# A change to a kernel

A Trainium2 kernel in raw Bass. Each change is traced through the code before it is run; then its result is given, and at the end why.

## The inputs

From the reference program:

~~~python
kernel_name = 'mk_seq_postln_d1_jaxref_r8_39df27'
_drawn_inputs = setup_inputs
def setup_inputs(seed: int=0):
    np.random.seed(seed)
    _w = jnp.asarray
    def _L0_attn_setup():
        import jax, jax.numpy as jnp
        import numpy as np
        D_MODEL = 128
        NUM_HEADS = 16
        D_K = D_MODEL // NUM_HEADS
        ROPE_THETA = 10000.0
        def _apply_rope(t):
            S, dk = (t.shape[-2], t.shape[-1])
            inv_freq = 1.0 / ROPE_THETA ** (jnp.arange(0, dk, 2) / dk)
            angles = jnp.outer(jnp.arange(S), inv_freq)
            cos = jnp.repeat(jnp.cos(angles), 2, axis=-1).astype(t.dtype)
            sin = jnp.repeat(jnp.sin(angles), 2, axis=-1).astype(t.dtype)
            t_even = t[..., 0::2]
            t_odd = t[..., 1::2]
            t_rot = jnp.stack([-t_odd, t_even], axis=-1).reshape(t.shape)
            return t * cos + t_rot * sin
        key = jax.random.key(seed)
        kx, kq, kk, kv, ko = jax.random.split(key, 5)
        B, S = (4, 256)
        std = (2.0 / (D_MODEL + D_MODEL)) ** 0.5
        def w(k):
            return jax.random.truncated_normal(k, -3.0, 3.0, (D_MODEL, D_MODEL), jnp.float32) * std
        return {'x': jax.random.normal(kx, (B, S, D_MODEL), jnp.float32), 'Wq': w(kq), 'Wk': w(kk), 'Wv': w(kv), 'Wo': w(ko)}
    _L0_attn_in = _L0_attn_setup()
    def _L0_ffn_setup():
        import jax, jax.numpy as jnp
        import numpy as np
        B, S, H, E, F = (2, 256, 128, 8, 512)
        key = jax.random.key(seed)
        k1, k2, k3, k4 = jax.random.split(key, 4)
        h = jax.random.normal(k1, (B, S, H), dtype=jnp.float32)
        Wr = jax.random.normal(k2, (H, E), dtype=jnp.float32) / np.sqrt(H)
        W1 = jax.random.normal(k3, (E, H, F), dtype=jnp.float32) / np.sqrt(H)
        W2 = jax.random.normal(k4, (E, F, H), dtype=jnp.float32) / np.sqrt(F)
        return {'h': h, 'Wr': Wr, 'W1': W1, 'W2': W2}
    _L0_ffn_in = _L0_ffn_setup()
    _d = {'L0_attn_x': _L0_attn_in['x'], 'L0_attn_Wq': _L0_attn_in['Wq'], 'L0_attn_Wk': _L0_attn_in['Wk'], 'L0_attn_Wv': _L0_attn_in['Wv'], 'L0_attn_Wo': _L0_attn_in['Wo'], 'L0_ffn_Wr': _L0_ffn_in['Wr'], 'L0_ffn_W1': _L0_ffn_in['W1'], 'L0_ffn_W2': _L0_ffn_in['W2']}
    _x0 = _d['L0_attn_x']
    _d['L0_attn_x'] = jax.random.normal(jax.random.fold_in(jax.random.key(seed), 1), (4, 1024, 128), dtype=_x0.dtype)
    del _x0
    return _d
def setup_inputs(seed=0):
    import zlib
    import numpy as np
    out = dict(_drawn_inputs(seed))
    spreads = {}
    factors = {}
    for name, (base, spread) in spreads.items():
        noise = np.random.default_rng([zlib.crc32(name.encode()), seed]).standard_normal(out[name].shape)
        drawn = base * np.exp(spread * noise) if base else spread * noise
        out[name] = jnp.asarray(drawn.astype(out[name].dtype))
    for name, factor in factors.items():
        out[name] = (out[name] * factor).astype(out[name].dtype)
    return out
~~~

## The kernel

This version passes the check below. Parts that the changes do not touch are left out, as marked.

~~~python
from contextlib import ExitStack
import numpy as np
import concourse.bass as bass
from concourse import mybir
# ... lines 5 to 10 stand in the diff
P = 128
D = 128
H = 16
DK = D // H
G = 4
# ... lines 16 to 22 stand in the diff
    out = []
    for half in range(2):
        for j in range(4 * half + 4):
            w = 512 - max(0, P * j - 512 * half)
            out += [(half, j, (0, 1, 2, 3))] if w <= 256 else [(half, j, (0, 1)), (half, j, (2, 3))]
    return out
# ... lines 29 to 40 stand in the diff
NE, NM = len(E_ITEMS), len(M_ITEMS)
M_HALF = sum(1 for m in M_ITEMS if m[0] == 0)
E_HALF = sum(1 for e in E_ITEMS if e[0] == 0)
DIAGONAL = [j >= 4 * half for half, j, _ in E_ITEMS]
PV_GROUPS = sorted({(half, j) for half, j, _ in E_ITEMS})
PV_LAST = [max(n for n, e in enumerate(E_ITEMS) if e[:2] == g) for g in PV_GROUPS]
GROUP_OF = [PV_GROUPS.index(e[:2]) for e in E_ITEMS]
PV_PARTS = [1 if j == 0 else GROUP_OF.count(n) for n, (_, j) in enumerate(PV_GROUPS)]
NPV = len(PV_GROUPS)
# ... lines 50 to 63 stand in the diff
        share = sum(e_work[start:e + 1]) / sum(e_work[start:])
        while n < len(maxima) and sum(m_work[:n + 1]) <= share * sum(m_work) + 1:
            steps.append(maxima[n])
# ... lines 67 to 70 left out
def output_steps(db, g, first):
    before = {} if first else {2: [("C", *unit_before(db, g), 1)], 4: [("N", *unit_before(db, g), 1)]}
# ... lines 73 to 75 left out
        before[1] = [("MT", db, g, 1)]
# ... lines 77 to 82 left out
        for e, steps in plan.items():
            out[e] = out.get(e, []) + steps
    return out
# ... lines 86 to 94 stand in the diff
    choice = [one("R", i) for i in range(CHOICE_STEPS)]
    rank = [one("K", i) for i in range(RANK_STEPS)]
    scatter = [one("S", t) for t in range(16)]
# ... lines 98 to 107 left out
    steps = steps + [("D", 0, 0, i) for i in range(-sum(x[0] in IN_SLOT for x in steps) % SLOTS)]
# ... lines 109 to 119 left out
def units_0_1():
    end0, end1 = ending(0)
    own = {6: [("SK", 1, 3, 0)], 8: laid(3)}
# ... lines 123 to 130 stand in the diff
    steps += first[:M_HALF + LEAD]
    steps += frame(1, 0, first[M_HALF + LEAD:], extra, stop=E_HALF)
    steps += second[:3] + [("MT", 1, 0, 1)] + second[3:LEAD]
# ... lines 134 to 139 left out
    one = lambda kind, m=0: (kind, 0, 0, m)
# ... lines 141 to 144 left out
def build(nc, x, Wq, Wk, Wv, Wo, Wr, W1, W2, cos, sin, out):
    B, S, _ = x.shape
    E, _, F = W1.shape
    NT = S // P
    FC = F // P
    T = B * NT
    NTILES = 2 * T + E
    REGION = (T + 1) * P
# ... lines 153 to 156 left out
    before, n_before = steps_before()
# ... lines 158 to 161 left out
    with ctx:
        def sb(name, shape, dt=F32):
            return ctx.enter_context(nc.sbuf_tensor(name, shape, dt))
        def sem(name):
            return ctx.enter_context(nc.semaphore(name))
        slot = [ctx.enter_context(nc.psum_tensor(f"slot{i}", [P, 2, 512], F32)) for i in range(SLOTS)]
        opsum = [ctx.enter_context(nc.psum_tensor(f"opsum{i}", [P, 512], F32)) for i in range(2)]
        ident = sb("ident", [P, P])
        identb = sb("identb", [P, P], BF16)
        maskb = sb("maskb", [P, P], BF16)
        before_b = sb("before_b", [P, P], BF16)
        onesb = sb("onesb", [P, P], BF16)
        neg_half = sb("neg_half", [P, NT])
        blank = sb("blank", [P, NTILES - 2 * T + E, DW])
        counts = sb("counts", [P, NTILES], mybir.dt.int32)
# ... lines 177 to 183 left out
        run = sb("run", [P, NT + 1, E])
        stat = sb("stat", [P, 4, NT])
# ... lines 186 to 192 stand in the diff
        wq, wk, wv, wo = (sb(n, [P, D]) for n in ("wq", "wk", "wv", "wo"))
        wqr, wkr = sb("wqr", [P, D]), sb("wkr", [P, D])
        cosT, sinT = sb("cosT", [P, S]), sb("sinT", [P, S])
        xT = sb("xT", [P, S])
        tcos, tsin = sb("tcos", [P, S]), sb("tsin", [P, S])
# ... lines 198 to 215 stand in the diff
        attn = sb("attn", [P, NT, D])
        attnT = tcos
        res = rest[:, :].rearrange("p (t d) -> p t d", t=NT)
        sq = rope.rearrange("p (t d) -> p t d", t=NT)
        rt = [sb(f"rt{i}", [P, NT, E]) for i in range(5)]
        cntb = sb("cntb", [P, NT, E], BF16)
# ... lines 222 to 237 stand in the diff
        wrot = sem("wrot")
        filled = [sem(f"filled{i}") for i in range(SLOTS)]
        left = [sem(f"left{i}") for i in range(SLOTS)]
        vaug_done = sem("vaug_done")
# ... lines 242 to 248 stand in the diff
        osb_done = sem("osb_done")
        dve_chain = sem("dve_chain")
        dve_recip = sem("dve_recip")
        max_chain = sem("max_chain")
# ... lines 253 to 268 left out
        rt_exp = sem("rt_exp")
        scattered = sem("scattered")
# ... lines 271 to 276 stand in the diff
        block = phase.enter_context(nc.Block())
        def sections(eng, do):
            do(-1, before)
            with eng.Fori(0, B - 1) as b:
                do(b, body)
            do(B - 1, tail)
        def slot_of(b, n):
            if isinstance(b, int) and b < 0:
                return n % SLOTS, n // SLOTS
            return n % SLOTS, n_before // SLOTS + n // SLOTS + b * (n_body // SLOTS)
        def taken(eng, b, steps, kind, db, g, m):
            n = next(x[4] for x in steps if x[:4] == (kind, db, g, m))
            s, used = slot_of(b, n)
            eng.wait_ge(left[s], used + 1)
        def place(heads, h, w):
            return h % 2, (h // 2) * w if len(heads) == G else 0
# ... lines 293 to 304 left out
        def layer_norm(dve, k, y, sq, m):
# ... lines 306 to 310 left out
            elif m == 1:
                v.tensor_scalar(stat[:, 1, :], stat[:, 0, :], 1.0 / D, None, ALU.mult).then_inc(dve_chain, 1)
            elif m == 2:
                v.tensor_tensor(y, y, bc(stat[:, 1, :]), ALU.subtract).then_inc(dve_chain, 1)
# ... lines 315 to 317 left out
            elif m == 4:
                dve.wait_ge(dve_chain, 4 * k + 4)
                v.tensor_scalar(stat[:, 0, :], stat[:, 2, :], 1.0 / D, EPS, ALU.mult, ALU.add).then_inc(ln_var, 1)
            else:
# ... lines 322 to 334 stand in the diff
            xv = x.rearrange("b (t p) d -> p (b t) d", p=P)
            sp.dma_start(xall[:, 0:NT, :], xv[:, 0:NT, :]).then_inc(x_in, 16)
            for dst, src in ((wq, Wq), (wk, Wk), (wv, Wv), (wo, Wo), (cosT, cos), (sinT, sin)):
                sp.dma_start(dst[:, :], src).then_inc(w_in, 16)
            sp.dma_start(xall[:, NT:, :], xv[:, NT:, :]).then_inc(x_rest_in, 16)
# ... lines 340 to 365 stand in the diff
                sp.dma_start(x_rows[E * REGION + P * t:E * REGION + P * (t + 1), :], blank[:, E + t, :]).then_inc(spare_in, 16)
            def section(b, steps):
                for kind, db, g, m, n in steps:
                    if kind == "SQ":
# ... lines 370 to 381 stand in the diff
            sections(sp, section)
            sp.wait_ge(table_done, N_TABLE)
            for e in range(E):
                row = sp.value_load(tinfo[0:1, 2, e:e + 1], min_val=REGION * e, max_val=REGION * e + T * P)
                sp.dma_start(x_rows[bass.ds(row, P), :], blank[:, e, :]).then_inc(tails_in, 16)
        @block.tensor
        def _(pe):
            pe.sem_inc(pv_done, 1)
            pe.wait_ge(ident_done, 2)
            pe.wait_ge(x_in, 16)
            def pv_group(b, steps, db, g, n, part):
                half, j = PV_GROUPS[n]
                u = NG * (b + db) + g
                w = width(half, j)
                first, last = (0, w) if PV_PARTS[n] == 1 else (w // 2, w) if part == 0 else (0, w // 2)
# ... lines 397 to 412 left out
            def fill(b, steps, kind, db, g, m, n):
# ... lines 414 to 418 left out
                if kind == "P" and m == 0:
                    for t in range(NT):
# ... lines 421 to 423 left out
                        mm = nc.tensor.transpose(at(t), src, ident[:, :])
                elif kind == "P":
# ... lines 426 to 429 left out
                    if m < 5:
                        w = (wq, wqr, wk, wkr)[m - 1]
                        for c in range(2):
                            mm = nc.tensor.matmul(ps[:, c, :], w[:, :], xT[:, 512 * c:512 * c + 512],
                                                  start=True, stop=True)
                    else:
                        for t in range(NT):
# ... lines 437 to 471 stand in the diff
                    for t in range(4):
                        mm = nc.tensor.transpose(ps[:, 0, P * t:P * t + P], osb[:, m, P * t:P * t + P], ident[:, :])
                elif kind == "AT":
                    taken(pe, b, steps, "N", 0, NG - 1, 1)
                    for t in range(NT):
                        mm = nc.tensor.transpose(at(t), attn[:, t, :], ident[:, :])
                elif kind == "XT":
                    pe.wait_ge(x1_done, b + 1)
                    for t in range(NT):
                        mm = nc.tensor.transpose(at(t), x1[0][:, t, 0:D], ident[:, :])
                elif kind == "LG":
                    taken(pe, b, steps, "XT", 0, 0, 0)
                    pe.wait_ge(wr_in, 16)
                    for t in range(NT):
                        mm = nc.tensor.matmul(ps[:, 0, E * t:E * t + E], attnT[:, P * t:P * t + P], wr[:, :],
# ... lines 487 to 527 left out
        def _(act):
            act.sem_inc(osb_done, 2)
            def section(b, steps):
                for kind, db, g, m, n in steps:
# ... lines 532 to 536 left out
                    if kind == "P" and m == 5:
# ... lines 538 to 540 left out
                        nc.scalar.activation(vraw[:, :, :].rearrange("p a c -> p (a c)"), flat,
                                             ACT.Copy).then_inc(left[s], 1)
                    if kind == "E":
                        half, j, heads = E_ITEMS[m]
                        if not (steps is before and g == 0 and m < RING):
                            e = m - RING
                            act.wait_ge(pv_done, 2 + NPV * (NG * (b + db) + g + e // NE) + GROUP_OF[e % NE])
                        act.wait_ge(filled[s], used + 1)
                        wide = width(half, j) * len(heads) // 2
                        nc.scalar.activation(probs[m % RING][:, :, 0:wide], slot[s][:, :, 0:wide], ACT.Exp,
                                             scale=SCALE).then_inc(left[s], 1)
# ... lines 552 to 561 stand in the diff
                    if kind == "XT":
                        act.wait_ge(x1_done, b + 1)
                        nc.scalar.activation(x1[1][:, :, 0:D], x1[0][:, :, 0:D], ACT.Copy).then_inc(x1_twin, 1)
                    if kind in ("AT", "XT"):
                        act.wait_ge(filled[s], used + 1)
                        nc.scalar.activation(attnT[:, :], flat, ACT.Copy).then_inc(left[s], 1)
# ... lines 568 to 579 stand in the diff
                pair = w[:, :].rearrange("p (c two) -> p c two", two=2)
# ... lines 581 to 583 left out
            def section(b, steps):
                for kind, db, g, m, n in steps:
                    s, used = slot_of(b, n)
                    ps = slot[s]
                    flat = ps[:, :, :].rearrange("p a c -> p (a c)")
                    if kind == "P" and 1 <= m < 5:
# ... lines 590 to 596 stand in the diff
                            nc.vector.tensor_tensor(tsin[:, :], flat, sinT[:, :], ALU.mult).then_inc(left[s], 1)
# ... lines 598 to 629 stand in the diff
                        view = ps[:, 0, :].rearrange("p (t h c) -> p t h c", t=4, h=G)
                        nc.vector.reciprocal(rsum[:, m, :, :], view[:, :, :, DK]).then_inc(dve_recip, 1)
                        dve.wait_ge(dve_recip, 2 * u + m + 1)
                        nc.vector.tensor_tensor(
                            attn[:, 4 * m:4 * m + 4, G * DK * g:G * DK * (g + 1)].rearrange("p t (h c) -> p t h c", h=G),
                            view[:, :, :, 0:DK], rsum[:, m, :, :].unsqueeze(3).to_broadcast([P, 4, G, DK]),
                            ALU.mult).then_inc(left[s], 1)
                    if kind == "O":
                        dve.wait_ge(filled[s], used + 1)
# ... lines 639 to 659 left out
                    if kind == "CT":
                        dve.wait_ge(filled[s], used + 1)
                        nc.vector.tensor_copy(before_it[:, :, :, :].rearrange("p w t e -> p (w t e)"),
                                              ps[:, 0, 0:2 * NT * E]).then_inc(left[s], 1)
# ... lines 664 to 667 left out
                    if kind == "X":
                        dve.wait_ge(x_rest_in, 16)
                        dve.wait_ge(vaug_done, NG * (b + 1))
                        settled()
                        nc.vector.tensor_copy(xnext[:, :, :], xall[:, tokens(b + 1), :]).then_inc(xnext_done, 1)
# ... lines 673 to 678 stand in the diff
                return s_.unsqueeze(2).to_broadcast([P, s_.shape[1], E])
# ... lines 680 to 784 left out
            dve.wait_ge(rt_chain, RT * B)
            dve.wait_ge(x1_kept, B)
            tables(dve)
        @block.gpsimd
        def _(pool):
            pool.sem_inc(x1_free, 1)
            nc.gpsimd.memset(ident[:, :], 0.0).then_inc(ident_done, 1)
            pool.wait_ge(ident_done, 1)
# ... lines 793 to 800 stand in the diff
                                    pattern=[[-1, P]], channel_multiplier=1).then_inc(consts, 1)
            pool.wait_ge(ident_done, 2)
            nc.gpsimd.tensor_copy(identb[:, :], ident[:, :]).then_inc(consts, 1)
            nc.gpsimd.memset(neg_half[:, :], -0.5).then_inc(consts, 1)
            nc.gpsimd.memset(blank[:, :, :], 0.0).then_inc(consts, 1)
            nc.gpsimd.memset(onesb[:, :], 1.0).then_inc(consts, 1)
            nc.gpsimd.memset(before_b[:, :], 1.0).then_inc(consts, 1)
            nc.gpsimd.iota(counts[:, :], [[1, NTILES]], base=0, channel_multiplier=0).then_inc(consts, 1)
            nc.gpsimd.iota(y_row[:, :, :], [[T * P, 2], [P, NT]], base=0, channel_multiplier=1).then_inc(consts, 1)
            pool.wait_ge(consts, 9)
            nc.gpsimd.iota(blank[:, :, D].bitcast(U32), [[P, NTILES - 2 * T + E]], base=2 * T * P,
                           channel_multiplier=1).then_inc(consts, 1)
            nc.gpsimd.affine_select(out=before_b[:, :], in_=before_b[:, :], compare_op=ALU.is_gt, fill=0.0, base=0,
                                    pattern=[[1, P]], channel_multiplier=-1).then_inc(consts, 1)
            nc.gpsimd.tensor_copy(tile_no[:, :], counts[:, :]).then_inc(consts, 1)
            nc.gpsimd.tensor_copy(y_of[:, :, :], y_row[:, :, :]).then_inc(consts, 1)
            pool.wait_ge(consts, 13)
            nc.gpsimd.tensor_scalar(first_rows[:, :], tile_no[:, 0:E], float(REGION), 0.0, ALU.mult, ALU.add
                                    ).then_inc(consts, 1)
            nc.gpsimd.tensor_scalar(rev[:, :], tile_no[:, 0:E], -1.0, float(E), ALU.mult, ALU.add
                                    ).then_inc(consts, 1)
            nc.gpsimd.memset(tinfo[:, :, :], 0).then_inc(consts, 1)
            for g in range(NG):
                nc.gpsimd.memset(vaug[g][:, :, :, :], 0.0).then_inc(consts, 1)
            pool.wait_ge(consts, 16 + NG)
            for g in range(NG):
                nc.gpsimd.memset(vaug[g][:, :, :, DK:DK + 1], 1.0).then_inc(consts, 1)
            pool.wait_ge(consts, N_CONSTS)
            def settled():
                pool.sem_inc(pool_settled, 1)
            def lay_v(g):
                settled()
# ... lines 833 to 856 stand in the diff
                            taken(pool, b, steps, "P", 1, 0, 5)
# ... lines 858 to 866 stand in the diff
                        w = width(half, j)
                        if len(heads) == G:
                            v = probs[m % RING][:, :, 0:2 * w].rearrange("p a (j q) -> p a j q", j=2)[:, :, :, 0:P]
                            pattern = [[0, 2], [0, 2], [1, P]]
                        else:
                            v = probs[m % RING][:, :, 0:P]
                            pattern = [[0, 2], [1, P]]
                        settled()
                        nc.gpsimd.affine_select(out=v, in_=v, compare_op=ALU.is_ge, fill=0.0, base=0,
                                                pattern=pattern, channel_multiplier=-1).then_inc(masked, 1)
# ... lines 877 to 897 left out
        def sb(name, shape, dt=F32):
            return experts.enter_context(nc.sbuf_tensor(name, shape, dt))
        XB, SB = 8, 4
# ... lines 901 to 1081 left out
def kernel(**inputs):
# ... lines 1083 to 1085 left out
    B, S, _ = inputs["L0_attn_x"].shape
# ... lines 1087 to 1089 left out
    for name, a in given.items():
        arrays[f"in_{name}_dram"] = a
        args.append(nc.dram_tensor(f"in_{name}_dram", a.shape, mybir.dt.from_np(a.dtype), kind="ExternalInput").ap())
# ... lines 1093 to 1096 left out
~~~

## The check

Each version is built for the chip and then run in the instruction-level simulator with its race detector on. The run must end, and the outputs must be finite and agree with the reference within bounds. A version can fail by a data race, a semaphore race, a deadlock, NaN or inf, wrong values, a read of memory that it has not written, or a refusal by the build. The simulator fills memory that was never written with NaN and refuses most reads of bytes that still belong to an earlier tile.

## Change 1, to the kernel above

~~~diff
--- before.py
+++ after.py
@@ -5,6 +5,7 @@
 F32 = mybir.dt.float32
 BF16 = mybir.dt.bfloat16
 U32 = mybir.dt.uint32
+F32R = mybir.dt.float32r
 ALU = mybir.AluOpType
 ACT = mybir.ActivationFunctionType
 AX = mybir.AxisListType
@@ -16,7 +17,11 @@
 NG = H // G
 NEG = -3.0e38
 EPS = 1e-5
-SHIFT_AT = 96
+TILE_ROWS = 64
+PRODUCT_ROWS = 4 * DK
+SHIFT_AT = 40
+SCORE_ROWS = SHIFT_AT + 2
+HIGH_BITS = 0xFFFFF000
 SLOTS = 3
 RING = 4
 def score_items():
@@ -29,12 +34,9 @@
 def max_items():
     out = []
     for i in range(8):
-        if i < 2:
-            out.append((0, i, (0, 1, 2, 3)))
-        elif i < 4:
-            out += [(0, i, (0, 1)), (0, i, (2, 3))]
-        else:
-            out += [(1, i, (h,)) for h in range(G)]
+        for part, keys in enumerate([512, P * (i - 3)] if i >= 4 else [P * (i + 1)]):
+            whole = keys <= 256
+            out += [(i // 4, i, part, keys, heads) for heads in ([(0, 1, 2, 3)] if whole else [(0, 1), (2, 3)])]
     return out
 E_ITEMS = score_items()
 M_ITEMS = max_items()
@@ -50,14 +52,14 @@
 IN_SLOT = ("E", "M", "MT", "N", "P", "AT", "O", "XT", "LG", "CT", "D")
 LEAD = 7
 M_FIXED = 220
-LN_STEPS, CHOICE_STEPS, RANK_STEPS = 6, 24, 16
+LN_STEPS, CHOICE_STEPS, RANK_STEPS, SPLIT_STEPS = 6, 24, 16, 3
 def maxima_of(db, g):
     items = [("M", db, g, m) for m in range(NM)]
     return items[:M_HALF + 2] + [("MT", db, g, 0)] + items[M_HALF + 2:]
 def frame(db, g, maxima, extra, start=0, stop=NE, late=0):
     e_work = [0 if e < start + late else (512 - max(0, P * j - 512 * half)) * len(heads)
               for e, (half, j, heads) in enumerate(E_ITEMS[:stop])]
-    m_work = [P * (M_ITEMS[m][1] + 1) * len(M_ITEMS[m][2]) + M_FIXED if kind == "M" else M_FIXED
+    m_work = [M_ITEMS[m][3] * len(M_ITEMS[m][4]) + M_FIXED if kind == "M" else M_FIXED
               for kind, _, _, m in maxima]
     steps, n = [], 0
     for e in range(start, stop):
@@ -86,9 +88,9 @@
 def projection_plan():
     p = lambda *ms: [("P", 1, 0, m) for m in ms]
     split = lambda which, i: [("G", 1, which, i)]
-    return {0: p(0), 1: p(1), 2: p(2), 4: split(0, 0), 5: p(3) + split(0, 1), 6: split(0, 2), 7: p(4) + split(0, 3),
-            8: split(0, 4) + [("SQ", 1, 0, 0)], 9: split(1, 0), 10: split(1, 1), 11: split(1, 2) + p(5),
-            12: split(1, 3), 13: split(1, 4) + [("SQ", 1, 0, 1), ("SK", 1, 0, 0)]}
+    return {0: p(0), 1: p(1), 2: p(2), 4: split(0, 0), 5: p(3), 6: split(0, 1) + split(0, 2), 7: p(4),
+            8: [("SQ", 1, 0, 0)] + split(1, 0), 10: split(1, 1) + split(1, 2), 11: p(5),
+            12: [("SQ", 1, 0, 1), ("SK", 1, 0, 0)]}
 def ending(db):
     one = lambda kind, m=0: (kind, db, 0, m)
     ln = [one("L", i) for i in range(LN_STEPS)]
@@ -123,8 +125,8 @@
     return (frame(1, 0, maxima_of(1, 1), merge(output_steps(1, 0, False), end0, own))
             + frame(1, 1, maxima_of(1, 2), merge(output_steps(1, 1, False), end1)))
 def steps_before():
-    steps = [("P", 1, 0, m) for m in range(3)] + [("G", 1, 0, i) for i in range(5)] + [("SQ", 1, 0, 0)]
-    steps += [("P", 1, 0, 3), ("P", 1, 0, 4)] + [("G", 1, 1, i) for i in range(5)] + [("SQ", 1, 0, 1)]
+    steps = [("P", 1, 0, m) for m in range(3)] + [("G", 1, 0, i) for i in range(SPLIT_STEPS)] + [("SQ", 1, 0, 0)]
+    steps += [("P", 1, 0, 3), ("P", 1, 0, 4)] + [("G", 1, 1, i) for i in range(SPLIT_STEPS)] + [("SQ", 1, 0, 1)]
     steps += [("SK", 1, g, 0) for g in range(NG)] + [("P", 1, 0, 5)] + laid(*range(NG))
     first, second = maxima_of(1, 0), maxima_of(1, 1)
     extra = output_steps(1, 0, True)
@@ -186,7 +188,9 @@
         tinfo = sb("tinfo", [P, 3, NTILES], mybir.dt.int32)
         x_rows = nc.dram_tensor("x_rows", ((E + 1) * REGION, DW), F32).ap()
         y_rows = nc.dram_tensor("y_rows", ((NTILES + E) * P, D), F32).ap()
-        w2s = sb("w2s", [P, E, FC, D])
+        early_at = nc.sbuf_base
+        early = sb("early", [P, E * FC * D])
+        w2s = nc.alloc_sbuf_tensor_at("w2s", [P, E, FC, D], F32, offset=early_at)
         attention = ctx.enter_context(ExitStack())
         def sb(name, shape, dt=F32):
             return attention.enter_context(nc.sbuf_tensor(name, shape, dt))
@@ -198,18 +202,16 @@
         wide_rope = sb("wide_rope", [P, NT * DW])
         rope = wide_rope[:, 0:S]
         rest = sb("rest", [P, S])
-        parts = sb("parts", [P, 2, 3, S], BF16)
+        parts = sb("parts", [P, 2, 2, S])
         vraw = sb("vraw", [P, NT, D])
         xnext = vraw
         vaug = [sb(f"vaug{g}", [P, NT, G, 32]) for g in range(NG)]
-        stq = [sb(f"stq{g}", [P, 2, G, 512], BF16) for g in range(NG)]
-        early = w2s[:, :, :, :].rearrange("p e c d -> p (e c d)").bitcast(BF16)
-        stk = [early[:, G * S * g:G * S * (g + 1)].rearrange("p (h k) -> p h k", h=G) for g in range(2)]
-        stk += [sb(f"stk{g}", [P, G, S], BF16)[:, :, :] for g in range(2, NG)]
-        negm = sb("negm", [P, 2, 2, 16])
-        mrow = sb("mrow", [16, 2, P])
-        mrest = sb("mrest", [16, 2, P])
-        mparts = sb("mparts", [16, 2, 3, P], BF16)
+        stq = [sb(f"stq{g}", [P, 2, 2, 512]) for g in range(NG)]
+        stk = [early[:, 2 * S * g:2 * S * (g + 1)].rearrange("p (h k) -> p h k", h=2) for g in range(2)]
+        stk += [sb(f"stk{g}", [P, 2, S])[:, :, :] for g in range(2, NG)]
+        negm = sb("negm", [P, 2, 3, 16])
+        mparts = sb("mparts", [P, 2, 2, 2, 2, 8])
+        mrow = sb("mrow", [32, 2, P])
         probs = [sb(f"probs{i}", [P, 2, 512]) for i in range(RING)]
         osb = sb("osb", [P, 2, 512])
         rsum = sb("rsum", [P, 2, 4, G])
@@ -222,16 +224,15 @@
         before_it = sb("before_it", [P, 2, NT, E])
         rs = sb("rs", [P, 4, NT])
         row_f = sb("row_f", [P, 2, NT])
-        tbl = sb("tbl", [P, 8, NTILES])
+        tbl = cosT[:, 0:8 * NTILES].rearrange("p (i t) -> p i t", i=8)
         x1 = (sb("x1", [P, NT, DW]), wide_rope[:, :].rearrange("p (t d) -> p t d", t=NT))
         y_of = sb("y_of", [P, 2, NT])
         xr = sb("xr", [P, 2, NT], U32)
-        q_dram = nc.dram_tensor("q_dram", (B, H, 3, DK, S), BF16).ap()
-        k_dram = nc.dram_tensor("k_dram", (B, H, 5, DK, S), BF16).ap()
+        q_dram = nc.dram_tensor("q_dram", (B, H, 2, DK, S), F32).ap()
+        k_dram = nc.dram_tensor("k_dram", (B, H, 4, DK, S), F32).ap()
         x_in = sem("x_in")
         x_rest_in = sem("x_rest_in")
         ident_done = sem("ident_done")
-        keys_zeroed = sem("keys_zeroed")
         zeroed = [sem(f"zeroed{g}") for g in range(NG)]
         w_in = sem("w_in")
         consts = sem("consts")
@@ -242,7 +243,7 @@
         split_chain = sem("split_chain")
         parts_out = sem("parts_out")
         stack_in = [sem(f"stack_in{g}") for g in range(NG)]
-        mparts_done = sem("mparts_done")
+        max_split = sem("max_split")
         mrow_in = [sem(f"mrow_in{i}") for i in range(2)]
         masked = sem("masked")
         pv_done = sem("pv_done")
@@ -271,6 +272,7 @@
         table_done = sem("table_done")
         tails_in = sem("tails_in")
         w2_in = sem("w2_in")
+        PART_STORES, STACK_LOADS = 16 * 6, 16 * 10
         N_TABLE = 17 + E
         N_CONSTS = 16 + 2 * NG
         phase = ctx.enter_context(ExitStack())
@@ -322,13 +324,14 @@
                 dve.wait_ge(ln_pow, k + 1)
         def split_step(eng, ops, bb, which, m):
             if m:
-                eng.wait_ge(split_chain, 5 * (2 * bb + which) + m)
+                eng.wait_ge(split_chain, SPLIT_STEPS * (2 * bb + which) + m)
             if m == 0:
                 ops.tensor_tensor(rope, tcos[:, :], tsin[:, :], ALU.add).then_inc(split_chain, 1)
-            elif m == 2:
-                ops.tensor_tensor(rest[:, :], rope, parts[:, which, 0, :], ALU.subtract).then_inc(split_chain, 1)
+            elif m == 1:
+                ops.tensor_scalar(parts[:, which, 0, :].bitcast(U32), rope.bitcast(U32), HIGH_BITS, None,
+                                  ALU.bitwise_and).then_inc(split_chain, 1)
             else:
-                ops.tensor_tensor(parts[:, which, 2, :], rest[:, :], parts[:, which, 1, :], ALU.subtract
+                ops.tensor_tensor(parts[:, which, 1, :], rope, parts[:, which, 0, :], ALU.subtract
                                   ).then_inc(split_chain, 1)
         @block.sync
         def _(sp):
@@ -340,26 +343,28 @@
             sp.dma_start(wr[:, :], Wr).then_inc(wr_in, 16)
             sp.dma_start(w1s[:, :, :], W1.rearrange("e h f -> h e f")).then_inc(we_in, 16)
             def store_parts(bb, which):
-                sp.wait_ge(split_chain, 5 * (2 * bb + which + 1))
-                dram = (q_dram, k_dram)[which]
-                for at in range(dram.shape[2]):
-                    sp.dma_start(dram[bb, :, at], parts[:, which, at % 3, :]).then_inc(parts_out, 16)
+                sp.wait_ge(split_chain, SPLIT_STEPS * (2 * bb + which + 1))
+                for at, part in enumerate(((0, 1), (0, 0, 1, 1))[which]):
+                    sp.dma_start((q_dram, k_dram)[which][bb, :, at], parts[:, which, part, :]).then_inc(parts_out, 16)
             def load_stack(bb, g):
-                sp.wait_ge(parts_out, 128 * bb + 128)
-                heads = slice(G * g, G * g + G)
-                for r in range(3):
-                    rows = slice(3 * DK * r, 3 * DK * (r + 1))
-                    q_src = q_dram[bb, heads].rearrange("h n d s -> (n d) h s")
-                    for half in range(2):
-                        sp.dma_start(stq[g][rows, half, :, :],
-                                     q_src[:, :, 512 * half:512 * half + 512]).then_inc(stack_in[g], 16)
-                    sp.dma_start(stk[g][rows, :, :],
-                                 k_dram[bb, heads, r:r + 3].rearrange("h n d s -> (n d) h s")).then_inc(stack_in[g], 16)
-            def shift_rows(u, g, half):
-                sp.wait_ge(mparts_done, 2 * u + half + 1)
-                for part in range(3):
-                    sp.dma_start(stq[g][SHIFT_AT + part:SHIFT_AT + part + 1, half, :, :],
-                                 mparts[:, half, part, :]).then_inc(mrow_in[half], 16)
+                sp.wait_ge(parts_out, PART_STORES * (bb + 1))
+                for a in range(2):
+                    heads = q_dram[bb, G * g:G * g + G].rearrange("(j a) n d s -> a (n d) j s", a=2)[a]
+                    for r in range(2):
+                        rows = slice(TILE_ROWS * a + 2 * DK * r, TILE_ROWS * a + 2 * DK * (r + 1))
+                        for half in range(2):
+                            sp.dma_start(stq[g][rows, half, :, :], heads[:, :, 512 * half:512 * half + 512]
+                                         ).then_inc(stack_in[g], 16)
+                    sp.dma_start(stk[g][TILE_ROWS * a:TILE_ROWS * a + PRODUCT_ROWS, :, :],
+                                 k_dram[bb, G * g:G * g + G].rearrange("(j a) n d s -> a (n d) j s", a=2)[a]
+                                 ).then_inc(stack_in[g], 16)
+            def shift_rows(b, n, g, half):
+                s, used = slot_of(b, n)
+                sp.wait_ge(left[s], used + 1)
+                for a in range(2):
+                    row = TILE_ROWS * a + SHIFT_AT
+                    sp.dma_start(stq[g][row:row + 2, half, :, :],
+                                 mrow[16 * a:16 * a + 16, half, :]).then_inc(mrow_in[half], 16)
             for t in range(NTILES - 2 * T):
                 if t == 0:
                     sp.wait_ge(consts, N_CONSTS)
@@ -370,12 +375,12 @@
                         store_parts(b + db, m)
                     if kind == "SK":
                         if steps is before:
-                            sp.wait_ge(zeroed[g], 2)
+                            sp.wait_ge(zeroed[g], 3)
                         else:
                             sp.wait_ge(pv_done, 1 + NPV * (NG * b + g + 1))
                         load_stack(b + db, g)
                     if kind == "MT":
-                        shift_rows(NG * (b + db) + g, g, m)
+                        shift_rows(b, n, g, m)
                     if kind == "W2":
                         sp.wait_ge(pv_done, 1 + NPV * (NG * b + 2))
                         sp.dma_start(w2s[:, :, :, :], W2.rearrange("e (c p) h -> p e c h", p=P)).then_inc(w2_in, 16)
@@ -437,35 +442,42 @@
                             mm = nc.tensor.matmul(at(t), xT[:, P * t:P * t + P], wv[:, :], start=True, stop=True,
                                                   skip_group_check=True)
                 elif kind == "M":
-                    half, i, heads = M_ITEMS[m]
+                    half, i, part, keys, heads = M_ITEMS[m]
                     if m == 0:
-                        pe.wait_ge(stack_in[g], 16 * 9 * (b + db + 1))
+                        pe.wait_ge(stack_in[g], STACK_LOADS * (b + db + 1))
                         if steps is before and g == 0:
                             pe.wait_ge(consts, N_CONSTS)
-                    keys = P * (i + 1)
+                    diag = part == i // 4
                     for h in heads:
-                        for c in range(0, keys, 512):
-                            w = min(512, keys - c)
-                            bank, col = (c // 512, 0) if len(heads) == 1 else place(heads, h, keys)
-                            diag = c + w == keys
-                            mm = nc.tensor.matmul(ps[:, bank, col:col + w], stq[g][0:SHIFT_AT, half, h, P * (i % 4):P * (i % 4) + P],
-                                                  stk[g][0:SHIFT_AT, h, c:c + w], start=True, stop=not diag,
-                                                  skip_group_check=True)
-                            if diag:
-                                mm = nc.tensor.matmul(ps[:, bank, col + w - P:col + w], identb[:, :], maskb[:, :],
-                                                      start=False, stop=True, skip_group_check=True)
+                        a, j = h % 2, h // 2
+                        bank, col = place(heads, h, keys)
+                        rows = slice(TILE_ROWS * a, TILE_ROWS * a + SHIFT_AT)
+                        mm = nc.tensor.matmul(ps[:, bank, col:col + keys], stq[g][rows, half, j, P * (i % 4):P * (i % 4) + P].bitcast(F32R),
+                                              stk[g][rows, j, 512 * part:512 * part + keys].bitcast(F32R),
+                                              start=col == 0, stop=not diag, skip_group_check=True)
+                    if diag:
+                        for k in range(2):
+                            for a in range(2):
+                                rows = slice(TILE_ROWS * (a ^ k), TILE_ROWS * (a ^ k) + TILE_ROWS)
+                                pairs = len(heads) // 2
+                                on = ps[:, a, 0:pairs * keys].rearrange("p (j k) -> p j k", j=pairs)[:, :, keys - P:keys]
+                                mm = nc.tensor.matmul(on, identb[rows, :],
+                                                      maskb[rows, :].unsqueeze(1).to_broadcast([TILE_ROWS, pairs, P]),
+                                                      start=False, stop=k == 1, skip_group_check=True)
                 elif kind == "MT":
-                    taken(pe, b, steps, "M", db, g, NM - 1 if m else M_HALF - 1)
-                    mm = nc.tensor.transpose(ps[0:16, 0, 0:P], negm[:, g % 2, m, :], ident[:, :])
+                    pe.wait_ge(max_split, 2 * (NG * (b + db) + g) + m + 1)
+                    mm = nc.tensor.transpose(ps[0:32, 0, 0:P], mparts[:, g % 2, m].rearrange("p a n k -> p (a n k)"),
+                                             ident[:, :])
                 elif kind == "E":
                     half, j, heads = E_ITEMS[m]
                     if m in (0, E_HALF):
-                        pe.wait_ge(mrow_in[half], 48 * (NG * (b + db) + g + 1))
+                        pe.wait_ge(mrow_in[half], 32 * (NG * (b + db) + g + 1))
                     w = width(half, j)
                     for h in heads:
                         bank, col = place(heads, h, w)
-                        mm = nc.tensor.matmul(ps[:, bank, col:col + w], stk[g][:, h, P * j:P * j + P],
-                                              stq[g][:, half, h, 512 - w:512],
+                        rows = slice(TILE_ROWS * (h % 2), TILE_ROWS * (h % 2) + SCORE_ROWS)
+                        mm = nc.tensor.matmul(ps[:, bank, col:col + w], stk[g][rows, h // 2, P * j:P * j + P].bitcast(F32R),
+                                              stq[g][rows, half, h // 2, 512 - w:512].bitcast(F32R),
                                               start=True, stop=True, skip_group_check=True)
                 elif kind == "N":
                     pe.wait_ge(osb_done, 2 + 2 * (NG * (b + db) + g) + m + 1)
@@ -552,10 +564,6 @@
                     if kind == "C":
                         act.wait_ge(pv_done, 1 + NPV * (NG * (b + db) + g) + (NPV if m else 4))
                         nc.scalar.activation(osb[:, m, :], opsum[m][:, :], ACT.Copy).then_inc(osb_done, 1)
-                    if kind == "G" and m in (1, 3):
-                        act.wait_ge(split_chain, 5 * (2 * (b + db) + g) + m)
-                        nc.scalar.activation(parts[:, g, m // 2, :], rope if m == 1 else rest[:, :],
-                                             ACT.Copy).then_inc(split_chain, 1)
                     if kind == "R" and m == 2:
                         act.wait_ge(rt_chain, RT * b + 2)
                         nc.scalar.activation(rt[1][:, :, :], rt[0][:, :, :], ACT.Exp).then_inc(rt_exp, 1)
@@ -568,12 +576,10 @@
             sections(act, section)
         @block.vector
         def _(dve):
-            two_ones = float(np.array([0x3F803F80], np.uint32).view(np.float32)[0])
-            keys = [stk[g].rearrange("p h k -> p (h k)").bitcast(F32) for g in range(NG)]
             def stack_keys(g):
-                nc.vector.memset(keys[g], 0.0).then_inc(keys_zeroed, 1)
-                dve.wait_ge(keys_zeroed, g + 1)
-                nc.vector.memset(keys[g][SHIFT_AT:SHIFT_AT + 3, :], two_ones).then_inc(zeroed[g], 1)
+                for a in range(2):
+                    ones = slice(TILE_ROWS * a + PRODUCT_ROWS, TILE_ROWS * (a + 1))
+                    nc.vector.memset(stk[g][ones, :, :], 1.0).then_inc(zeroed[g], 1)
             stack_keys(0)
             dve.wait_ge(w_in, 96)
             for w, r in ((wq, wqr), (wk, wkr)):
@@ -590,7 +596,7 @@
                         dve.wait_ge(filled[s], used + 1)
                         if m in (1, 3) and not (steps is before and m == 1):
                             which = (m - 3) // 2
-                            dve.wait_ge(split_chain, 5 * (2 * (b + db) + which) + 1)
+                            dve.wait_ge(split_chain, SPLIT_STEPS * (2 * (b + db) + which) + 1)
                         if m % 2:
                             nc.vector.tensor_tensor(tcos[:, :], flat, cosT[:, :], ALU.mult).then_inc(left[s], 1)
                         else:
@@ -598,32 +604,31 @@
                     if kind == "SQ" and steps is before and m == 1:
                         for unit in range(1, NG):
                             stack_keys(unit)
-                    if kind == "G" and m % 2 == 0 and steps is before:
+                    if kind == "G" and (m == 1 or steps is before):
                         if m == 0:
                             taken(dve, b, steps, "P", 1, 0, 2 * g + 1)
                             taken(dve, b, steps, "P", 1, 0, 2 * g + 2)
                         split_step(dve, nc.vector, b + db, g, m)
                     if kind == "M":
-                        half, i, heads = M_ITEMS[m]
+                        half, i, part, keys, heads = M_ITEMS[m]
                         dve.wait_ge(filled[s], used + 1)
-                        keys = P * (i + 1)
-                        out_ = negm[:, g % 2, half, :].rearrange("p (j a q) -> p a j q", a=2, j=2)
+                        out_ = negm[:, g % 2, half + part, :].rearrange("p (a j q) -> p a j q", a=2, j=2)
                         q = i % 4
                         if len(heads) == G:
                             src = ps[:, :, 0:2 * keys].rearrange("p a (j k) -> p a j k", j=2)
                             dst = out_[:, :, :, q]
-                        elif len(heads) == 2:
+                        else:
                             src = ps[:, :, 0:keys]
                             dst = out_[:, :, heads[0] // 2, q]
-                        else:
-                            src = flat[:, 0:keys]
-                            dst = out_[:, heads[0] % 2, heads[0] // 2, q:q + 1]
                         nc.vector.tensor_reduce(dst, src, AX.X, ALU.max, negate=True).then_inc(left[s], 1)
+                        if m in (M_HALF - 1, NM - 1):
+                            split_max(b, NG * (b + db) + g, g, half, s, used)
                     if kind == "MT":
+                        u = NG * (b + db) + g
                         dve.wait_ge(filled[s], used + 1)
                         if not (steps is before and g == 0):
-                            dve.wait_ge(mparts_done, 2 * (NG * (b + db) + g - 1) + m + 1)
-                        nc.vector.tensor_copy(mrow[:, m, :], ps[0:16, 0, 0:P]).then_inc(left[s], 1)
+                            dve.wait_ge(mrow_in[m], 32 * u)
+                        nc.vector.tensor_copy(mrow[:, m, :], ps[0:32, 0, 0:P]).then_inc(left[s], 1)
                     if kind == "N":
                         u = NG * (b + db) + g
                         dve.wait_ge(filled[s], used + 1)
@@ -673,6 +678,18 @@
                     if kind == "D":
                         dve.wait_ge(filled[s], used + 1)
                         dve.sem_inc(left[s], 1)
+            def split_max(b, u, g, half, s, used):
+                whole = negm[:, g % 2, half, :]
+                high, low = (mparts[:, g % 2, half, :, part, :] for part in range(2))
+                dve.wait_ge(left[s], used + 1)
+                if half:
+                    nc.vector.tensor_tensor(whole, whole, negm[:, g % 2, 2, :], ALU.min).then_inc(max_chain, 1)
+                    dve.wait_ge(max_chain, 3 * u + 2)
+                whole = whole.rearrange("p (a k) -> p a k", a=2)
+                nc.vector.tensor_scalar(high.bitcast(U32), whole.bitcast(U32), HIGH_BITS, None, ALU.bitwise_and
+                                        ).then_inc(max_chain, 1)
+                dve.wait_ge(max_chain, 3 * u + (3 if half else 1))
+                nc.vector.tensor_tensor(low, whole, high, ALU.subtract).then_inc(max_split, 1)
             def settled():
                 dve.sem_inc(dve_settled, 1)
             def over_experts(s_):
@@ -793,8 +810,7 @@
             nc.gpsimd.affine_select(out=ident[:, :], in_=ident[:, :], compare_op=ALU.not_equal, fill=1.0, base=0,
                                     pattern=[[-1, P]], channel_multiplier=1).then_inc(ident_done, 1)
             for g in range(NG):
-                nc.gpsimd.memset(stq[g][:, :, :, :].rearrange("p a h q -> p (a h q)").bitcast(F32), 0.0
-                                 ).then_inc(zeroed[g], 1)
+                nc.gpsimd.memset(stq[g][:, :, :, :], 0.0).then_inc(zeroed[g], 1)
             nc.gpsimd.memset(maskb[:, :], 0.0).then_inc(consts, 1)
             pool.wait_ge(consts, 1)
             nc.gpsimd.affine_select(out=maskb[:, :], in_=maskb[:, :], compare_op=ALU.is_ge, fill=NEG, base=0,
@@ -833,24 +849,12 @@
                 nc.gpsimd.tensor_copy(vaug[g][:, :, :, 0:DK],
                                       vraw[:, :, G * DK * g:G * DK * (g + 1)].rearrange("p t (h c) -> p t h c", h=G)
                                       ).then_inc(vaug_done, 1)
-            def split_max(u, first, m):
-                if not first:
-                    pool.wait_ge(mrow_in[m], 48 * u)
-                k = 3 * (2 * u + m)
-                a, r, p = mrow[:, m, :], mrest[:, m, :], mparts[:, m]
-                settled()
-                nc.gpsimd.tensor_copy(p[:, 0, :], a).then_inc(max_chain, 1)
-                pool.wait_ge(max_chain, k + 1)
-                nc.gpsimd.tensor_tensor(r, a, p[:, 0, :], ALU.subtract).then_inc(max_chain, 1)
-                nc.gpsimd.tensor_tensor(p[:, 1, :], a, p[:, 0, :], ALU.subtract).then_inc(max_chain, 1)
-                pool.wait_ge(max_chain, k + 3)
-                nc.gpsimd.tensor_tensor(p[:, 2, :], r, p[:, 1, :], ALU.subtract).then_inc(mparts_done, 1)
             def section(b, steps):
                 for kind, db, g, m, n in steps:
                     if kind == "G" and m % 2 == 0 and steps is not before:
                         if m == 0:
                             taken(pool, b, steps, "P", 1, 0, 2 * g + 2)
-                            pool.wait_ge(parts_out, 128 * (b + db))
+                            pool.wait_ge(parts_out, PART_STORES * (b + db))
                         split_step(pool, nc.gpsimd, b + db, g, m)
                     if kind == "V":
                         if (steps is before or steps is body) and g == 0:
@@ -858,9 +862,6 @@
                         if steps is not before:
                             pool.wait_ge(pv_done, 1 + NPV * (NG * b + g + 1))
                         lay_v(g)
-                    if kind == "MT":
-                        taken(pool, b, steps, "MT", db, g, m)
-                        split_max(NG * (b + db) + g, steps is before and g == 0, m)
                     if kind == "E" and DIAGONAL[m]:
                         half, j, heads = E_ITEMS[m]
                         taken(pool, b, steps, "E", db, g, m)
~~~

### Trace

1. The hunks in order.
- Constants: `F32R`, `TILE_ROWS=64`, `PRODUCT_ROWS=32`, `SHIFT_AT=40`, `SCORE_ROWS=42`, `HIGH_BITS`.
- `max_items` now gives five-field items cut at 512 keys.
- `SPLIT_STEPS=3`, with new weights in `frame`, `projection_plan` and `steps_before`.
- `early` and `w2s` share an address.
- `parts`, `stq`, `stk`, `negm`, `mparts` and `mrow` are reshaped, and `mrest` is gone.
- `tbl` lies over `cosT`. The DRAM parts are float32.
- `keys_zeroed` and `mparts_done` are gone, and `max_split` is new.
- `split_step`, `store_parts`, `load_stack` and `shift_rows` are rewritten.
- The PE kinds M, MT and E are rewritten, M and E with row tiles. ACT loses G. DVE gains G step 1 and `split_max`. Pool loses MT.

2. Item lists. For i=0,1 there is one item each (keys 128, 256), and for i=2,3 two each, so `M_HALF`=6. For i=4,5 there are two items for part 0 and one for part 1. For i=6,7 there are two and two. `NM`=20. `maxima_of` puts MT 0 at index 8, inside `first[:13]`, so unit 0's first E half has its MT. `second[:3] + [MT(1,0,1)]` follows all of `first`. The slot count is padded with D steps. Nothing disagrees.

3. Is the SBUF space still enough? `parts` goes from 12288 to 16384 bytes (+4096). `negm` goes from 256 to 384 (+128). `mrest` drops 1024, `mparts` goes from 1536 to 512 (-1024), and `tbl` drops 8*72*4=2304. `stq` and `stk` stay at 8 KiB each. The net is -128 bytes, so it fits where the old one did. `early` is 4096 floats, exactly two stacks of 2*1024. `w2s` has the same size, at `early_at`.

4. Does the W2 load overwrite keys still in use? SP waits `pv_done` for units 0 and 1 of that batch before `w2s` is written, and PV of a unit follows its E matmuls. This is the old rule at the same bytes. Whether `nc.sbuf_base` equals the address given to `early` depends on alignment in the allocator. The sizes printed just above it are multiples of 32 bytes (`tinfo` is 864), so no offset shows.

5. `tbl` over `cosT`: 576 of 1024 columns. `cosT` is read only by DVE in kind P, and `tables(dve)` comes after all sections and behind DVE's own wait `rt_chain` RT*B. The body of `tables` is left out.

6. Stack contents. The q parts are (high, low), loaded twice: rows 0-15 and 16-31 of each 64-row tile. The k parts are (high, high, low, low) in 32 rows. The products are hh, lh, hl, ll, which is complete. Head h=2j+a comes from "(j a)", and PE uses `h % 2`, `h // 2`; these agree. `stk` rows 32-63 and 96-127 are memset to 1.0 and `stq` rows 32-41 to 0. M reads rows 0-39, so it adds zero. E reads 42 rows, including the two shift rows. All read rows are written: `zeroed[g]` reaches 3 (one Pool, two DVE), and SP waits 3 before loading.

7. DMA counts. `load_stack` issues 2*(4+1)=10 DMAs, 160, as in `STACK_LOADS`. The stores are 2+4=6, 96, as in `PART_STORES`. Shift: two DMAs, 32 per unit and half. PE waits 32*(u+1), and DVE waits 32*u before rewriting `mrow`. These PE and DVE waits are each for everything issued so far, so the in-flight mixing of which the DMA page of the Trainium skill warns does not arise in them.

8. Shift row layout. `mparts` transposes to partition a*16+n*8+j*4+q. `mrow[16a:16a+16]` runs n, j, q, 128 columns. The destination is [2 rows, j, 512], the same order of 2048 elements. SP waits `left[s]` of the MT slot, which DVE increments on the copy into `mrow`.

9. `split_max` semaphores. For u=0: the high part of half 0 makes `max_chain` 1, wait 1. Half 1: min makes 2, wait 3*0+2; high makes 3, wait 3. For u=5: 16, 17, 18 against waits 16, 17, 18. `max_split` reaches 2u+half+1, which PE awaits. The first `left[s]` wait is met by the reduce just issued, and earlier reduces precede it in a strict FIFO. `negm` index 2 is filled for all heads by part 1 of i=4..7 before the min. Values are negated, so min is right.

10. Is `mparts` rewritten while PE reads it? Unit u+2 shares the buffer. DVE has passed `filled[s]` of MT for u before M of u+2, which lies a frame later. This is ordered.

11. `split_step`. Body batch bb: Pool m=0 waits `left` of P and `parts_out` 96*bb, then the chain is 6bb+1. DVE m=1 waits that, so its write to `parts[...,0,:]` inherits the store wait. Pool m=2 waits 6bb+2. SP waits 6bb+3, then 6bb+6. P 3 on DVE waits 6bb+1; the plan has G0 at step 4 and P 3 at step 5. P 1 waits 6bb-2, the m=0 of the former k split. There is no cycle: Pool's m=0 at step 8 needs P 4 at step 7. In `before`, all three run on DVE with waits.

12. ACT no longer reads `rope`, so does its later write of `x1[1]` still follow the readers? `x1_done` for batch b comes from DVE, after that queue handled M of batch b+1. Those needed `stack_in`, the stores and split step 3. It holds.

13. PSUM flags. With four heads, h=0 writes bank 0 at column 0 with start, h=1 bank 1 with start, and h=2 and h=3 write the second columns without start. The bits there are clear, so they overwrite. The masks then accumulate on set bits. The PSUM page says a `first_mm` clears the whole bank, and `start=col == 0` respects that. E uses start on each head, but nothing accumulates after.

14. Row tiles meeting in one bank. Heads put tile a in bank a only. Masks run (tile 0, bank 0), (tile 1, bank 1), (tile 1, bank 0), (tile 0, bank 1). The PSUM page warns that different row tiles may not write one bank at once. The third mask must wait for the second on its own tile. The second started after the first, with the same length, and matmuls complete in order. So the first has left bank 0, and the fourth likewise finds bank 1 free. The semaphores do not enforce it; the order does. A detector stricter than that could object.

15. Mask values: `identb[rows]` against `maskb[rows]` gives partitions 0-63 their rows from one half and zeros from the other, and the two sum to the full mask. The output is at most 256 columns in one bank.

16. Operands. K=40 or 42 starts at partition 0 or 64, both legal. Both sides are float32r. The AND on `U32` runs on DVE, not Pool, and the raw immediate is what the bit mode wants; the constant is also exact in fp32. High keeps 11 stored mantissa bits and low fits in 12, so reduced multiplier precision costs nothing. Whether the builder demands rounded producers for float32r is something the Trainium skill does not say.

17. Can DVE's new wait on SP deadlock? MT of u waits for the shift of u-1, roughly a frame earlier in SP order. SP's waits in between concern PV and splits from earlier steps, not work behind MT of u.

18. Weighing: every count, layout and overlap closes. The riskiest access is the third mask matmul into a bank written by the other row tile, closed by the `a ^ k` order. The remaining doubts are the float32r rule and the allocator address. The forecast is a pass.

Verdict before the run: it passes the check (chance of passing: 77 in 100).

### Result

The version failed with a data race.

~~~text
PsumBankConflict: PSUM bank conflict (core 0): PE WRITE(slot0) and the earlier PE WRITE(slot0) both use PSUM bank 0, partitions 0-31, and nothing orders them: the earlier instruction is PE instruction #29 and engine PE is only synchronized with PE instructions through #16. PSUM collision: two Tensor Engine matmuls from different row tiles (stationary operands at SBUF partitions 0 and 64, tiling mode 64x128) write the same PSUM bank quadrant (partitions 0-127 and 0-127) without ordering. The PE array runs different row tiles of one tiling mode concurrently; on trn2 this is NRT error 1004 (PSUM_COLLISION) at 4 or more fp32 columns per matmul and silently wrong sums at 1-2 columns.
Prior Instruction I-568 :  PE Matmult out=[dt.float32@slot0_set:[[1024, 128], [1, 256]]] in=[dt.bfloat16@maskb_set:[[128, 64], [0, 2], [1, 128]], dt.bfloat16@identb_set:[[128, 64], [1, 128]]] start_tensor_calc=False stop_tensor_calc=False tile_size=(64, 128) tile_position=(0, 0) 
Current Instruction I-570 :  PE Matmult out=[dt.float32@slot0_set:[[1024, 128], [1, 256]]] in=[dt.bfloat16@maskb_set+8192:[[128, 64], [0, 2], [1, 128]], dt.bfloat16@identb_set+8192:[[128, 64], [1, 128]]] start_tensor_calc=False stop_tensor_calc=True tile_size=(64, 128) tile_position=(64, 0) 
~~~

## Trying a fix

Both instructions write slot0 bank 0 at columns 0-255. I-568 reads `identb` and `maskb` from partition 0 (k=0, a=0); I-570 reads them from partition 64 (k=1, a=0). The line `rows = slice(TILE_ROWS * (a ^ k), ...)` therefore sends two row tiles of mode 64x128 to one bank. PE instruction #29 is the earlier one, and PE is synchronized only through #16. Step 14 named this meeting but took completion order for separation; later completion does not stop overlapping PSUM writes. Each bank needs its mask without a second 64-row tile. One 128-row product per bank supplies it, without swapped copies of the constants or a new semaphore. Elsewhere, M head products and E already keep tile `h % 2` in bank `h % 2`.

~~~diff
--- before.py
+++ after.py
@@ -457,12 +457,10 @@
                                               start=col == 0, stop=not diag, skip_group_check=True)
                     if diag:
-                        for k in range(2):
-                            for a in range(2):
-                                rows = slice(TILE_ROWS * (a ^ k), TILE_ROWS * (a ^ k) + TILE_ROWS)
-                                pairs = len(heads) // 2
-                                on = ps[:, a, 0:pairs * keys].rearrange("p (j k) -> p j k", j=pairs)[:, :, keys - P:keys]
-                                mm = nc.tensor.matmul(on, identb[rows, :],
-                                                      maskb[rows, :].unsqueeze(1).to_broadcast([TILE_ROWS, pairs, P]),
-                                                      start=False, stop=k == 1, skip_group_check=True)
+                        for a in range(2):
+                            pairs = len(heads) // 2
+                            on = ps[:, a, 0:pairs * keys].rearrange("p (j k) -> p j k", j=pairs)[:, :, keys - P:keys]
+                            mm = nc.tensor.matmul(on, identb[:, :],
+                                                  maskb[:, :].unsqueeze(1).to_broadcast([P, pairs, P]),
+                                                  start=False, stop=True, skip_group_check=True)
                 elif kind == "MT":
                     pe.wait_ge(max_split, 2 * (NG * (b + db) + g) + m + 1)
~~~

The two mask products span all 128 rows, so no bank receives both 64-row tiles, and each product adds the complete mask once. The last one still carries the fill signal; space and counts stay unchanged. The new risk is the passage from a 64-row head product to a 128-row mask in one bank: the message limits concurrency to row tiles of one mode, so queue order likely suffices. A later fault may also have been hidden. A pass is more likely than not. Chance of passing: 77 in 100.

The patched version failed with a data race.

~~~text
RaceCondition: Single-core race (core 0)
WRITE(wide_rope) without proper synchronization with prior op READ(wide_rope) which is Pool instruction #71, but this WRITE is only synchronized with Pool instructions through #69.
Prior Instruction I-5329 :  PL TensorTensor wait:S[split_chain]>=R[Pool_tmp_5326] out=[dt.float32@parts_set+1024:[[4096, 128], [1, 1024]]] in=[dt.float32@wide_rope_set:[[1040, 128], [1, 1024]], dt.float32@parts_set:[[4096, 128], [1, 1024]]] op=AluOpType.subtract  update:S[split_chain]++1
Current Instruction I-5334 :  PL TensorTensor wait:S[parts_out]>=R[Pool_tmp_5315] out=[dt.float32@wide_rope_set:[[1040, 128], [1, 1024]]] in=[dt.float32@tcos_set:[[1024, 128], [1, 1024]], dt.float32@tsin_set:[[1024, 128], [1, 1024]]] op=AluOpType.add  update:S[split_chain]++1
~~~

### A second try, on top of the first

The PSUM conflict no longer shows; another fault that it hid does. I-5329, Pool #71, is split step 2: `rope` minus high part into `parts`. I-5334 is step 0 of the next split and writes `rope`, synchronized only through Pool #69. Its `parts_out` wait counts whole earlier batches, so for `g == 1` it says nothing of the same batch's q split. Change 1 shortened the split: formerly step 4 waited for step 2, the last reader of `rope`, and read `rest` itself. Now the final step reads `rope`, and no later Pool wait covers its increment. Step 0 has to wait for all increments of preceding splits, `SPLIT_STEPS * (2 * (b + db) + g)`. The Pool call site suffices; in `before` the splits run on DVE.

~~~diff
--- before.py
+++ after.py
@@ -854,4 +854,5 @@
                             taken(pool, b, steps, "P", 1, 0, 2 * g + 2)
                             pool.wait_ge(parts_out, PART_STORES * (b + db))
+                            pool.wait_ge(split_chain, SPLIT_STEPS * (2 * (b + db) + g))
                         split_step(pool, nc.gpsimd, b + db, g, m)
                     if kind == "V":
~~~

For batch bb the new wait asks for 6bb before the q split and 6bb+3 before the k split. Both counts come from steps placed earlier, and the next increment belongs to the instruction behind the wait, so neither deadlock nor semaphore race should follow. No space is added. The remaining risk is another ordering lost with the old Pool work on the maxima, or a late fault in the reused `cosT` or `early` bytes. A pass is likelier than not. Chance of passing: 72 in 100.

The patched version passed the check.

The run confirms the two patches together; the patched version was not run on a chip. They cure both reported faults. The mask's row tiling is given up, and at `g == 0` the new wait repeats what `parts_out` covers. In the second cause, "no later Pool wait covers its increment" is false: the k split's step 2 waits for 6bb+5, and the next batch waits on `parts_out`. None covers it before the k split's step 0.

## Why change 1 failed

The PSUM page leaves to software the ordering of different row tiles in one bank. Before the change every mask product spanned all 128 rows, and the score products in its bank started at partition 0, so no two row tiles met.

For the second fault, the check asks that a Pool instruction that overwrites what an earlier one reads come after a wait that covers the reader or an explicit drain. Here both start at partition 0, so each Q7 core rewrites only partitions that it read itself; whether a chip would go wrong was not run.

On a chip, overlap would give error 1004 at this width. Whether the two mask products really overlap, given the matmul between them, was not run.

The trace in hindsight. Step 14 found the exact pair and closed it wrongly. It said "So the first has left bank 0" and "The semaphores do not enforce it; the order does." The TensorE page gives in-order starts and ends, yet has matmuls on different row tiles running together about 4 ns apart; in-order completion does not exclude overlap. `rows = slice(TILE_ROWS * (a ^ k), ...)` beside `ps[:, a, ...]`, with no wait between, showed the fault before the run.

Step 18 repeated the error by naming the `a ^ k` order as what closes the risk; queue order alone does not close it.

Step 11 listed the waits of Pool's `m == 0` as `left` and `parts_out` 96*bb, and did not ask which of them covers the q split's step 2 before the k split rewrites `rope`. Neither does, and the second run failed there. In `before` the same steps run on DVE, and the patched version passed with them unchanged.

To carry over. When matmuls are split over row tiles, list for each PSUM bank every row tile that writes it. Two different row tiles of one tiling mode that write the same quadrant of one bank need a real wait or an explicit drain between them; queue order and equal lengths do not replace it. When a chain of steps is shortened, find again the last reader of each buffer and the wait that covers it before the next write.
